# A change to a kernel

A Trainium2 kernel in raw Bass. Each change is traced through the code before it is run; then its result is given, and at the end why.

## The inputs

From the reference program:

~~~python
kernel_name = 'mk_prb_d1_jaxref_r8_9a9192'
~~~

The reference program's inputs, by name, type and shape:

~~~text
L0_attn_x: float32 [8, 1024, 128]
L0_attn_Wq: float32 [16, 128]
L0_attn_bq: float32 [16]
L0_attn_Wk: float32 [16, 128]
L0_attn_bk: float32 [16]
L0_attn_Wv: float32 [128, 128]
L0_attn_bv: float32 [128]
L0_attn_gamma: float32 [1]
L0_ffn_norm_weight: float32 [128]
L0_ffn_router_weight: float32 [16, 128]
L0_ffn_router_bias: float32 [16]
L0_ffn_fc1_weight: float32 [12, 512, 128]
L0_ffn_fc1_bias: float32 [12, 512]
L0_ffn_fc2_weight: float32 [12, 128, 512]
L0_ffn_fc2_bias: float32 [12, 128]
L0_ffn_constant_vectors: float32 [2, 128]
~~~

## The kernel

This version passes the check below. Parts that the changes do not touch are left out, as marked.

~~~python
from contextlib import ExitStack
import concourse.bass as bass
from concourse import mybir
F32 = mybir.dt.float32
BF16 = mybir.dt.bfloat16
I32 = mybir.dt.int32
ALU = mybir.AluOpType
ACT = mybir.ActivationFunctionType
AX = mybir.AxisListType
P = 128
B, M, C = 8, 1024, 128
T = B * M
NT = T // P
TB = M // P
H, DV, DQ = 8, 16, 2
HG = 4
NHG = H // HG
GT = 4
GW = GT * P
HALF = 512
QP = H * DQ
KROW = 64
PROWS = KROW + 3 * QP
NPROD = 3 * 3 * DQ
NROW = NPROD + 1
DIRS = 16
E, E_MLP, FFN = 16, 12, 512
FC = FFN // P
MLP0 = E - E_MLP
CAP = T * 2 // E
SLOTS = E_MLP * CAP
ST = CAP // P
SKIP = float(1 << 20)
EPS = 1e-5
SLOPE = 0.2
C_ID, C_TRI, C_KDIR, C_PDIR, C_RDIR, C_BO = 0, 128, 256, 384, 512, 640
C_DESC, C_SCALE, NCONST = 648, 664, 665
def constants():
    import math
    import numpy as np
    c = np.zeros((P, NCONST), np.float32)
    c[:, C_ID:C_ID + P] = np.eye(P)
    c[:, C_TRI:C_TRI + P] = np.triu(np.ones((P, P)), 1)
    step = 2 * math.pi / DIRS
    for j in range(DIRS):
        u = np.array([math.cos(j * step), math.sin(j * step)])
        before = np.array([math.cos((j - 1) * step), math.sin((j - 1) * step)])
        after = np.array([math.cos((j + 1) * step), math.sin((j + 1) * step)])
        p = np.array([-before[1], before[0]])
        r = np.array([-after[1], after[0]])
        p, r = p / (p @ u), r / (r @ u)
        for h in range(H):
            for d in range(DQ):
                row, col = d * H + h, h * DIRS + j
                c[KROW + row, C_KDIR + col] = u[d]
                c[row, C_PDIR + col] = p[d]
                c[row, C_RDIR + col] = r[d]
            c[h * DIRS + j, C_BO + h] = 1.0
    c[:, C_DESC:C_DESC + E] = E - np.arange(E)
    c[:, C_SCALE] = 1.0
    c[KROW:, C_SCALE] = 1.0 / math.sqrt(DQ)
    return c
def build(nc, x, consts, w_qk, b_qk, w_vr, b_v, r_b, n_w, n_w_row, w1t, b1, w2t, b2, cvec, gamma, out):
    parts_dram = nc.dram_tensor("parts_dram", [2, NROW * H, T], BF16, kind="Internal").ap()
    disp = nc.dram_tensor("disp", [SLOTS, C], F32, kind="Internal").ap()
    eout = nc.dram_tensor("eout", [SLOTS, C], F32, kind="Internal").ap()
    with ExitStack() as ctx:
        def sb(name, shape, dt=F32):
            return ctx.enter_context(nc.sbuf_tensor(name, shape, dt))
        def sem(name):
            return ctx.enter_context(nc.semaphore(name))
        y = sb("y", [P, NT, C])
        xn2 = sb("xn2", [P, NT, C])
        va = sb("va", [P, NT, H, DV + 1])
        cst = sb("cst", [P, NCONST])
        ident = cst[:, C_ID:C_ID + P]
# ... lines 77 to 101 left out
        kz = sb("kz", [P, NHG, HG, M], BF16)
        q1 = sb("q1", [P, NHG, M], BF16)
        q2 = sb("q2", [P, NHG, M], BF16)
        vp = sb("vp", [P, NHG, TB, HG, 32])
        pr = sb("pr", [P, 2, HG, M])
        ot = sb("ot", [P, M])
        rg = sb("rg", [P, TB, HG])
        att = sb("att", [P, TB, HG, DV])
# ... lines 110 to 121 left out
        ef = pr[:, :, :, :].rearrange("p a b m -> p (a b) m")
        hs, dt_, dd, yo = ef[:, 0:4, :], ef[:, 4, :], ef[:, 5:7, :], ef[:, 7, :]
        b2s = pflat[:, 0:2 * C].rearrange("p (u c) -> p u c", c=C)
        g1 = xs[:].rearrange("p u t c -> p (u t) c").rearrange("p (k c2) c -> p k c2 c", c2=2)
        ps = ctx.enter_context(nc.psum_tensor("ps", [P, 8, HALF], F32))
        ps_t, ps_qk, ps_v, ps_ku, ps_p = ps[:, 0, :], ps[:, 1, :], ps[:, 2:4, :], ps[:, 4:6, :], ps[:, 6:8, :]
        ps_s = [ps[:, 0:2, :], ps[:, 2:4, :]]
        ps_acc, ps_o = ps[:, 4:6, :], ps[:, 6:8, :]
        names = ("x_in w_in zero_in const_rdy bns stat_d stat_a stat_rdy xn_rdy tr_rdy xnt_rdy proj_rdy "
                 "v_rdy y_upd hi_rdy rem_rdy mid_rdy lo_rdy xn2_a xn2_rdy v_evac lg_rdy parts_out0 parts_out1 ku_rdy kmax_rdy "
                 "p_rdy hat1_rdy hat_a hat_rdy u_rdy ub_rdy shift_rdy shift_out0 shift_out1 "
                 "half route rpool r_exp cnt_rdy pos_rdy ztile init_rdy kz_init "
                 "ld0 ld1 vp_rdy s1 relu s2 exps pv acc_evac o_rdy rg_rdy att_rdy y_att "
                 "scat staged pool_step carry "
                 "ed0 ed1 etr edt fc1 gel fc2 yo_rdy yo_out gath0 gath1 gath2 gath3 comb final").split()
        S = {n: sem(n) for n in names}
        block = ctx.enter_context(nc.Block())
        DV1 = DV + 1
        NLOAD = 16 * 3 * HG
        GS = 2 * NT
        ONE = 1
        FROM_ONE = ("xnt_rdy v_rdy v_evac lg_rdy kmax_rdy shift_rdy parts_out0 parts_out1 shift_out0 shift_out1 tr_rdy xn2_a "
                    "exps acc_evac att_rdy o_rdy y_att gel yo_rdy yo_out").split()
        PV0 = NHG * TB
        LO0 = 1
        CO0 = 4
        @block.sync
        def _(sp):
            with sp.Fori(0, B) as b:
                sp.dma_start(y[:, bass.ts(b, TB), :],
                             x[bass.ts(b, M), :].rearrange("(t p) c -> p t c", p=P)).then_inc(S["x_in"], 16)
            for dst, src in ((cst[:], consts), (wqk[:], w_qk), (bqk[0:PROWS, :], b_qk), (wvr[:], w_vr),
                             (bvr[:, 0:C], b_v), (rb[:], r_b.partition_broadcast(P)), (nw[:], n_w),
# ... lines 155 to 159 left out
            for hg in range(NHG):
                for g in range(HG):
                    r = 32 * g + NPROD
                    sp.dma_start(kz[r:r + 1, hg, g, :], rowones[:]).then_inc(S["kz_init"], 16)
            for e in range(E_MLP):
                sp.dma_start(disp[e * CAP:(e + 1) * CAP, :].rearrange("(p j) c -> p (j c)", p=P),
                             pr[:, 0, 3, :]).then_inc(S["zero_in"], 16)
            with sp.Fori(0, B) as b:
                for u in range(2):
# ... lines 169 to 180 left out
            for u in range(2):
                sp.wait_ge(S[f"parts_out{u}"], ONE + 64 * B)
                sp.wait_ge(S[f"shift_out{u}"], ONE + 16 * B)
            sp.wait_ge(S["kz_init"], 16 * NHG * HG)
            with sp.Fori(0, B) as b:
                for hg in range(NHG):
                    sp.wait_ge(S["pv"], NHG * TB * b + (hg + 1) * TB)
                    for g in range(HG):
                        h = hg * HG + g
                        tok = bass.ts(b, M)
                        krows = parts_dram[1, :, tok].rearrange("(r h) t -> h r t", h=H)[h]
                        qrows = parts_dram[0, :, tok].rearrange("(r h) t -> h r t", h=H)[h]
                        r = 32 * g
                        sp.dma_start(kz[r:r + NPROD, hg, g, :], krows[0:NPROD, :]).then_inc(S[f"ld{hg}"], 16)
                        sp.dma_start(q1[r:r + NPROD, hg, :], qrows[0:NPROD, :]).then_inc(S[f"ld{hg}"], 16)
                        sp.dma_start(q2[r:r + NROW, hg, :], qrows).then_inc(S[f"ld{hg}"], 16)
            sp.wait_ge(S["y_att"], ONE + NHG * B)
            sp.wait_ge(S["scat"], 16 * GS)
            def load_expert(e, u):
                for dst, src in ((w1[:, (2 * u) * FFN:(2 * u + 1) * FFN], w1t[bass.ds(e, 1), :, :].rearrange("a p f -> p (a f)")),
                                 (w1[:, (2 * u + 1) * FFN:(2 * u + 2) * FFN], w2t[bass.ds(e, 1), :, :].rearrange("a p f -> p (a f)")),
                                 (b1s[:, u, :], b1[bass.ds(e, 1), :, :].rearrange("a p f -> p (a f)")),
                                 (b2s[:, u, :], b2[bass.ds(e, 1), :].partition_broadcast(P)),
                                 (dd[:, u, :], disp[bass.ds(e * CAP, CAP), :].rearrange("(p j) c -> p (j c)", p=P))):
                    sp.dma_start(dst, src).then_inc(S[f"ed{u}"], 16)
            def store_expert(e):
                sp.wait_ge(S["yo_rdy"], ONE + e + 1)
                sp.dma_start(eout[bass.ds(e * CAP, CAP), :].rearrange("(p j) c -> p (j c)", p=P),
                             yo).then_inc(S["yo_out"], 16)
            for u in range(2):
                load_expert(u, u)
# ... lines 212 to 217 left out
            with sp.Fori(0, B) as b:
                sp.wait_ge(S["comb"], CO0 + TB * (b + 1))
                sp.dma_start(out[bass.ts(b, M), :].rearrange("(t p) c -> p t c", p=P),
                             y[:, bass.ts(b, TB), :]).then_inc(S["final"], 16)
            sp.wait_ge(S["final"], 16 * B)
        @block.gpsimd
        def _(pool):
# ... lines 225 to 227 left out
            pool.memset(va[:, :, :, DV:DV1], 1.0)
            pool.memset(vp[:], 0.0).then_inc(S["init_rdy"], 1)
            with pool.Fori(0, B) as b:
                for u in range(2):
# ... lines 232 to 239 left out
                    pool.sem_inc(S["carry"], 1)
# ... lines 241 to 244 left out
                    pool.tensor_tensor(rem[0:PROWS, u, :], v32[0:PROWS, u, :], parts[0:PROWS, u, 0, :],
                                       ALU.subtract).then_inc(S["rem_rdy"], 1)
                    pool.wait_ge(S["mid_rdy"], n + 1)
                    pool.tensor_tensor(parts[0:PROWS, u, 2, :], rem[0:PROWS, u, :], parts[0:PROWS, u, 1, :],
                                       ALU.subtract).then_inc(S["lo_rdy"], 1)
            pool.wait_ge(S["route"], 1)
            with pool.Fori(0, B) as b:
                for hg in range(NHG):
                    pool.wait_ge(S["pv"], NHG * TB * b + (hg + 1) * TB)
                    pool.wait_ge(S["v_evac"], ONE + 2 * B)
                    pool.tensor_copy(vp[:, hg, :, :, 0:DV1],
                                     va[:, bass.ts(b, TB), hg * HG:(hg + 1) * HG, :]).then_inc(S["vp_rdy"], 1)
                pool.wait_ge(S["zero_in"], 16 * E_MLP)
                pool.tensor_copy(xs[:].rearrange("p u t c -> p (u t) c"), xn2[:, bass.ds(b * TB, TB), :])
                pool.tensor_copy(idxs[:], idx[:, :, bass.ds(b * TB, TB)]).then_inc(S["staged"], 1)
                pool.wait_ge(S["staged"], b + 1)
                pool.sem_inc(S["carry"], 1)
                for t in range(TB):
                    for k in range(2):
                        pool.indirect_dma_start(
                            out=disp, out_offset=bass.IndirectOffsetOnAxis(ap=idxs[:, k, t:t + 1], axis=0),
                            in_=xs[:, t // GT, t % GT, :], in_offset=None,
                            bounds_check=SLOTS - 1, oob_is_err=False).then_inc(S["scat"], 16)
                for hg in range(NHG):
                    pool.wait_ge(S["att_rdy"], ONE + NHG * b + hg + 1)
                    pool.wait_ge(S["route"], 1)
                    ys = y[:, bass.ts(b, TB), hg * HG * DV:(hg + 1) * HG * DV]
                    pool.tensor_tensor(ys, ys, att[:, :, :, :].rearrange("p t g d -> p t (g d)"),
                                       ALU.add).then_inc(S["y_att"], 1)
                pool.wait_ge(S["scat"], 16 * 2 * TB * (b + 1))
            with pool.Fori(0, B) as b:
                tiles = bass.ds(b * TB, TB)
                pool.wait_ge(S["scat"], 16 * GS)
                xb, yb = xn2[:, tiles, :], y[:, tiles, :]
                for k in range(3):
                    weight = co[:, 2 + k, tiles].unsqueeze(2).broadcast_to([P, TB, C])
                    what = xb if k == 0 else cv[:, k - 1, :].unsqueeze(1).broadcast_to([P, TB, C])
                    pool.tensor_tensor(xb, what, weight, ALU.mult).then_inc(S["pool_step"], 1)
                    pool.wait_ge(S["pool_step"], 6 * b + 2 * k + 1)
                    pool.sem_inc(S["carry"], 1)
                    pool.tensor_tensor(yb, yb, xb, ALU.add).then_inc(S["pool_step"], 1)
                    pool.wait_ge(S["pool_step"], 6 * b + 2 * k + 2)
                    pool.sem_inc(S["carry"], 1)
            pool.wait_ge(S["yo_out"], ONE + 16 * E_MLP)
            with pool.Fori(0, B) as b:
                pool.tensor_copy(idxs[:], idx[:, :, bass.ds(b * TB, TB)]).then_inc(S["staged"], 1)
                pool.wait_ge(S["staged"], B + b + 1)
                for t in range(TB):
                    k = t % 4
                    pool.wait_ge(S["comb"], TB * b + t + 1)
                    pool.sem_inc(S["carry"], 1)
                    for c in range(2):
                        pool.indirect_dma_start(
                            out=g1[:, k, c, :], out_offset=None, in_=eout,
                            in_offset=bass.IndirectOffsetOnAxis(ap=idxs[:, c, t:t + 1], axis=0),
                            bounds_check=SLOTS - 1, oob_is_err=False).then_inc(S[f"gath{k}"], 16)
                for k in range(4):
                    pool.wait_ge(S[f"gath{k}"], 64 * (b + 1))
        @block.scalar
        def _(act):
# ... lines 305 to 309 left out
            with act.Fori(0, B) as b:
                for u in range(2):
                    n = 2 * b + u
                    act.wait_ge(S["tr_rdy"], ONE + n + 1)
                    act.copy(xnt[:, u, :], ps_t).then_inc(S["xnt_rdy"], 1)
                    act.wait_ge(S["proj_rdy"], n + 1)
                    for half in range(2):
                        last = act.copy(va[:, bass.ds(b * TB + u * GT + 2 * half, 2), :, 0:DV],
                                        ps_v[:, half, :].rearrange("p (t c) -> p t c", t=2)[:, :, 0:C]
                                        .rearrange("p t (h d) -> p t h d", h=H))
                    last.then_inc(S["v_evac"], 1)
                    act.wait_ge(S["v_rdy"], ONE + n + 1)
                    act.wait_ge(S[f"parts_out{u}"], ONE + 64 * b)
                    act.copy(parts[0:PROWS, u, 0, :], v32[0:PROWS, u, :]).then_inc(S["hi_rdy"], 1)
                    act.wait_ge(S["rem_rdy"], n + 1)
                    act.copy(parts[0:PROWS, u, 1, :], rem[0:PROWS, u, :]).then_inc(S["mid_rdy"], 1)
                for u in range(2):
                    n = 2 * b + u
                    act.wait_ge(S["p_rdy"], n + 1)
                    act.copy(hat1[:], ps_p[:, 0, :]).then_inc(S["hat1_rdy"], 1)
                    act.wait_ge(S["u_rdy"], n + 1)
                    act.mul(ub[:], ps_p[0:H, 0, :], -1.0).then_inc(S["ub_rdy"], 1)
            act.wait_ge(S["rpool"], 1)
            act.activation(big[:, 1, :], big[:, 0, :], ACT.Exp).then_inc(S["r_exp"], 1)
            act.wait_ge(S["route"], 1)
            with act.Fori(0, B) as b:
                for n in range(NHG * TB * HG):
                    kc, g = n // HG, n % HG
                    act.wait_ge(S["s2"], b * NHG * TB * HG + n + 1)
                    if g == 0:
                        act.wait_ge(S["pv"], PV0 + NHG * TB * b + kc - 1)
                    act.activation(pr[:, kc % 2, g, :], ps_s[n % 2].rearrange("p a m -> p (a m)"), ACT.Exp,
                                   scale=SLOPE).then_inc(S["exps"], 1)
            with act.Fori(0, E_MLP // 2) as k:
                for u in range(2):
                    e = 2 * k + u
                    for half in range(2):
                        act.wait_ge(S["etr"], 2 * e + half + 1)
                        act.copy(dt_[:, half * HALF:(half + 1) * HALF], ps[:, half, :]).then_inc(S["edt"], 1)
                    for f in range(FC):
                        for half in range(2):
                            n = f * 2 + half
                            act.wait_ge(S["fc1"], 8 * e + n + 1)
                            act.activation(hs[:, f, half * HALF:(half + 1) * HALF], ps[:, 2 + n % 4, :], ACT.Gelu,
                                           bias=b1s[:, u, f:f + 1]).then_inc(S["gel"], 1)
        @block.tensor
        def _(pe):
            pe.sem_inc(S["pv"], PV0)
            pe.wait_ge(S["const_rdy"], 2)
            pe.wait_ge(S["init_rdy"], 1)
            with pe.Fori(0, B) as b:
                for u in range(2):
# ... lines 362 to 364 left out
                    for t in range(GT):
                        last = pe.transpose(ps_t[:, t * P:(t + 1) * P], xs[:, u, t, :], ident)
                    last.then_inc(S["tr_rdy"], 1)
                    pe.wait_ge(S["xnt_rdy"], ONE + n + 1)
                    pe.wait_ge(S["v_rdy"], ONE + n)
                    pe.wait_ge(S["v_evac"], ONE + n)
                    pe.wait_ge(S["lg_rdy"], ONE + n)
                    pe.matmul(ps_qk[0:PROWS, :], wqk[:], xnt[:, u, :], start=True, stop=True)
                    for t in range(GT):
                        o = ps_v[:, t // 2, (t % 2) * 256:(t % 2) * 256 + C + E]
                        pe.matmul(o, xnt[:, u, t * P:(t + 1) * P], wvr[:], start=True, stop=False)
                        last = pe.matmul(o, ones1[:], bvr[:], start=False, stop=True)
                    last.then_inc(S["proj_rdy"], 1)
                    pe.wait_ge(S["hi_rdy"], n + 1)
                    pe.wait_ge(S["kmax_rdy"], ONE + b)
                    pe.matmul(ps_ku[:, u, :], cbf[KROW:KROW + QP, C_KDIR:C_KDIR + P], parts[KROW:KROW + QP, u, 0, :],
                              start=True, stop=True).then_inc(S["ku_rdy"], 1)
                for u in range(2):
                    n = 2 * b + u
                    pe.wait_ge(S["shift_rdy"], ONE + n)
                    pe.matmul(ps_p[:, 0, :], cbf[0:QP, C_PDIR:C_PDIR + P], parts[0:QP, u, 0, :], start=True, stop=True)
                    pe.matmul(ps_p[:, 1, :], cbf[0:QP, C_RDIR:C_RDIR + P], parts[0:QP, u, 0, :], start=True,
                              stop=True).then_inc(S["p_rdy"], 1)
                    pe.wait_ge(S["hat_rdy"], n + 1)
                    pe.matmul(ps_p[0:H, 0, :], cbf[:, C_BO:C_BO + H], hatm[:], start=True,
                              stop=True).then_inc(S["u_rdy"], 1)
            pe.wait_ge(S["cnt_rdy"], 1)
            for half in range(2):
                cols = slice(half * HALF, (half + 1) * HALF)
                pe.matmul(ps[:, half, :], cbf[:, C_TRI:C_TRI + P], cntb[:, 0:1024][:, cols], start=True, stop=False)
                last = pe.matmul(ps[:, half, :], onesb[:], cntb[:, 1024:2048][:, cols], start=False, stop=True)
            last.then_inc(S["pos_rdy"], 1)
            pe.wait_ge(S["route"], 1)
            NS = TB * HG
            with pe.Fori(0, B) as b:
                base = b * NHG * NS
                def scores(n):
                    hg, kc, g = n // NS, n % NS // HG, n % HG
                    if n % NS == 0:
                        pe.wait_ge(S[f"ld{hg}"], NLOAD * (b + 1))
                    if n >= 2:
                        pe.wait_ge(S["exps"], ONE + base + n - 1)
                    else:
                        pe.wait_ge(S["exps"], ONE + base)
                    for half in range(2):
                        last = pe.matmul(ps_s[n % 2][:, half, :], kz[:, hg, g, kc * P:(kc + 1) * P],
                                         q1[:, hg, half * HALF:(half + 1) * HALF], start=True, stop=True)
                    last.then_inc(S["s1"], 1)
                def shifted(n):
                    hg, kc, g = n // NS, n % NS // HG, n % HG
                    pe.wait_ge(S["relu"], base + n + 1)
                    for half in range(2):
                        last = pe.matmul(ps_s[n % 2][:, half, :], kz[:, hg, g, kc * P:(kc + 1) * P],
                                         q2[:, hg, half * HALF:(half + 1) * HALF], start=False, stop=True,
                                         skip_group_check=True)
                    last.then_inc(S["s2"], 1)
                def values(c):
                    hg, kc = c // TB, c % TB
                    pe.wait_ge(S["exps"], ONE + base + HG * (c + 1))
                    if kc == 0:
                        pe.wait_ge(S["vp_rdy"], NHG * b + hg + 1)
                        pe.wait_ge(S["acc_evac"], ONE + NHG * b + hg)
                    for half in range(2):
                        for g in range(HG):
                            last = pe.matmul(ps_acc[32 * g:32 * g + 32, half, :], vp[:, hg, kc, g, :],
                                             pr[:, c % 2, g, half * HALF:(half + 1) * HALF],
                                             start=(kc == 0), stop=(kc == TB - 1), tile_position=(0, 32 * g))
                    last.then_inc(S["pv"], 1)
                def turn(hg):
                    pe.wait_ge(S["acc_evac"], ONE + NHG * b + hg + 1)
                    pe.wait_ge(S["att_rdy"], ONE + NHG * b + hg)
                    for t in range(TB):
                        last = pe.transpose(ps_o[:, t // 4, (t % 4) * P:(t % 4 + 1) * P], ot[:, t * P:(t + 1) * P],
                                            ident)
                    last.then_inc(S["o_rdy"], 1)
                N = NHG * NS
                scores(0)
                for n in range(N):
                    if n + 1 < N:
                        scores(n + 1)
                    shifted(n)
                    if n % HG == 1 and n > HG:
                        values(n // HG - 1)
                    if n == NS + 4:
                        turn(0)
                values(NHG * TB - 1)
                turn(1)
            pe.wait_ge(S["y_att"], ONE + NHG * B)
            with pe.Fori(0, E_MLP // 2) as k:
                for u in range(2):
                    e = 2 * k + u
                    pe.wait_ge(S[f"ed{u}"], 80 * (k + 1))
                    for half in range(2):
                        for t in range(4):
                            j = half * 4 + t
                            last = pe.transpose(ps[:, half, t * P:(t + 1) * P], dd[:, u, j * P:(j + 1) * P], ident)
                        last.then_inc(S["etr"], 1)
                    pe.wait_ge(S["edt"], 2 * (e + 1))
                    pe.wait_ge(S["gel"], ONE + 8 * e)
                    for f in range(FC):
                        for half in range(2):
                            n = f * 2 + half
                            if n >= 4:
                                pe.wait_ge(S["gel"], ONE + 8 * e + n - 3)
                            pe.matmul(ps[:, 2 + n % 4, :], w1[:, 2 * u * FFN + f * P:2 * u * FFN + (f + 1) * P],
                                      dt_[:, half * HALF:(half + 1) * HALF], start=True, stop=True
                                      ).then_inc(S["fc1"], 1)
                    pe.wait_ge(S["gel"], ONE + 8 * (e + 1))
                    pe.wait_ge(S["yo_rdy"], ONE + e)
                    for j in range(ST):
                        o = ps[:, 6 + j // 4, (j % 4) * P:(j % 4 + 1) * P]
                        for f in range(FC):
                            last = pe.matmul(o, hs[:, f, j * P:(j + 1) * P],
                                             w1[:, (2 * u + 1) * FFN + f * P:(2 * u + 1) * FFN + (f + 1) * P],
                                             start=(f == 0), stop=(f == FC - 1))
                    last.then_inc(S["fc2"], 1)
        @block.vector
        def _(dve):
            step = [0]
            stat = S["bns"]
            def link(ins):
                step[0] += 1
                ins.then_inc(stat, 1)
                dve.wait_ge(stat, step[0])
# ... lines 489 to 494 left out
            dve.memset(q1[:].rearrange("p a m -> p (a m)").bitcast(F32), 0.0)
            dve.memset(q2[:].rearrange("p a m -> p (a m)").bitcast(F32), 0.0).then_inc(S["ztile"], 1)
            dve.memset(pr[:, 0, 3, :], 0.0).then_inc(S["ztile"], 1)
            dve.wait_ge(S["w_in"], 16 * 10)
            dve.tensor_copy(cbf[:], cst[:, 0:C_DESC]).then_inc(S["const_rdy"], 1)
# ... lines 500 to 502 left out
            with dve.Fori(0, B) as b:
                for t in range(TB):
                    last = dve.bn_stats(bst[:, bass.ds(b * TB + t, 1), :].rearrange("p a s -> p (a s)"),
                                        y[:, bass.ds(b * TB + t, 1), :].rearrange("p a c -> p (a c)"))
                last.then_inc(stat, 1)
            step[0] = B
            dve.wait_ge(stat, B)
# ... lines 510 to 516 left out
            link(dve.scalar_tensor_tensor(out=var, in0=s6, scalar=0.25, in1=var, op0=ALU.mult, op1=ALU.add))
            dve.tensor_scalar(s4, var, EPS, None, ALU.add).then_inc(S["stat_d"], 1)
            dve.wait_ge(S["stat_a"], 1)
            link(dve.reciprocal(rstd, rstd))
# ... lines 521 to 565 left out
            def per_tile(v):
                return v.unsqueeze(2).broadcast_to([P, NT, E])
            descb = desc.unsqueeze(1).broadcast_to([P, NT, E])
            dve.wait_ge(S["zero_in"], 16 * E_MLP)
            for u in range(2):
                dve.wait_ge(S[f"parts_out{u}"], ONE + 64 * B)
# ... lines 572 to 596 left out
            link(dve.tensor_copy(cntb[:, 0:1024], pr[:, 1, 2, :]))
            dve.tensor_tensor(cntb[:, 1024:2048], incl, pr[:, 1, 2, :], ALU.subtract).then_inc(S["cnt_rdy"], 1)
            dve.wait_ge(S["pos_rdy"], 1)
            pos = ps[:, 0:2, :].rearrange("p a m -> p (a m)").rearrange("p (e t) -> p t e", t=NT)
# ... lines 601 to 620 left out
            for n in range(3):
# ... lines 622 to 625 left out
                                              op1=ALU.mult))
                last = dve.tensor_tensor(co[:, 2 + n, :], sm[10], sm[11], ALU.add)
                if n < 2:
                    link(last)
            last.then_inc(S["route"], 1)
            dve.wait_ge(S["route"], 1)
            NS = TB * HG
            def finish(b, hg):
                m = NHG * b + hg
                dve.wait_ge(S["o_rdy"], ONE + m + 1)
                dve.wait_ge(S["y_att"], ONE + m)
                o3 = ps_o.rearrange("p a (t g c) -> p (a t) g c", g=HG, c=32)
                dve.reciprocal(rg[:], o3[:, :, :, DV]).then_inc(S["rg_rdy"], 1)
                dve.wait_ge(S["rg_rdy"], 2 * m + 1)
                dve.tensor_scalar(rg[:], rg[:], gam[:, 0:1], None, ALU.mult).then_inc(S["rg_rdy"], 1)
                dve.wait_ge(S["rg_rdy"], 2 * m + 2)
                for t in range(TB):
                    last = dve.tensor_tensor(att[:, t, :, :], o3[:, t, :, 0:DV],
                                             rg[:, t, :].unsqueeze(2).broadcast_to([P, HG, DV]), ALU.mult)
                last.then_inc(S["att_rdy"], 1)
            with dve.Fori(0, B) as b:
                base = b * NHG * NS
                def evacuate(hg):
                    dve.wait_ge(S["pv"], PV0 + NHG * TB * b + (hg + 1) * TB)
                    dve.wait_ge(S["o_rdy"], ONE + NHG * b + hg)
                    dve.tensor_copy(ot[:], ps_acc.rearrange("p a m -> p (a m)")).then_inc(S["acc_evac"], 1)
                for n in range(NHG * NS):
                    dve.wait_ge(S["s1"], base + n + 1)
                    s = ps_s[n % 2].rearrange("p a m -> p (a m)")
                    dve.tensor_scalar(s, s, 0.0, 1.0 / SLOPE - 1.0, ALU.max, ALU.mult).then_inc(S["relu"], 1)
                    if n == NS + 3:
                        evacuate(0)
                    if n == NS + 7:
                        finish(b, 0)
                evacuate(1)
                finish(b, 1)
            with dve.Fori(0, E_MLP // 2) as k:
                for u in range(2):
                    e = 2 * k + u
                    dve.wait_ge(S["fc2"], e + 1)
                    dve.wait_ge(S["yo_out"], ONE + 16 * e)
                    dve.tensor_tensor(yo.rearrange("p (j c) -> p j c", c=C),
                                      ps[:, 6:8, :].rearrange("p a (j c) -> p (a j) c", c=C),
                                      b2s[:, u, :].unsqueeze(1).broadcast_to([P, ST, C]), ALU.add
                                      ).then_inc(S["yo_rdy"], 1)
            dve.wait_ge(S["pool_step"], 6 * B)
            with dve.Fori(0, NT // 4) as q:
                for k in range(4):
# ... lines 674 to 676 left out
                    dve.scalar_tensor_tensor(out=yt, in0=g1[:, k, 0, :], scalar=co[:, 0, tt], in1=yt, op0=ALU.mult,
                                             op1=ALU.add).then_inc(S["half"], 1)
                    dve.wait_ge(S["half"], 4 * q + k + 1)
                    dve.scalar_tensor_tensor(out=yt, in0=g1[:, k, 1, :], scalar=co[:, 1, tt], in1=yt, op0=ALU.mult,
                                             op1=ALU.add).then_inc(S["comb"], 1)
_INS = ("x", "consts", "w_qk", "b_qk", "w_vr", "b_v", "r_b", "n_w", "n_w_row", "w1t", "b1", "w2t", "b2", "cvec",
        "gamma")
def layouts(i):
# ... lines 685 to 688 left out
    for n, width in (("W", C), ("b", 1)):
        r = np.zeros((PROWS, width), np.float32)
        r[0:3 * QP] = np.tile(q[n], (3, 1))
        r[KROW:] = np.tile(k[n], (3, 1))
# ... lines 693 to 710 left out
def kernel(**inputs):
# ... lines 712 to 717 left out
    for name in _INS:
        v = np.ascontiguousarray(laid[name])
        arrays[f"in_{name}"] = v
        args.append(nc.dram_tensor(f"in_{name}", v.shape, mybir.dt.from_np(v.dtype), kind="ExternalInput").ap())
    out = nc.dram_tensor("out", [T, C], F32, kind="ExternalOutput").ap()
# ... lines 723 to 726 left out
~~~

## The check

Each version is built for the chip and then run in the instruction-level simulator with its race detector on. The run must end, and the outputs must be finite and agree with the reference within bounds. A version can fail by a data race, a semaphore race, a deadlock, NaN or inf, wrong values, a read of memory that it has not written, or a refusal by the build. The simulator fills memory that was never written with NaN and refuses most reads of bytes that still belong to an earlier tile.

## Change 1, to the kernel above

~~~diff
--- before.py
+++ after.py
@@ -33,6 +33,12 @@
 SKIP = float(1 << 20)
 EPS = 1e-5
 SLOPE = 0.2
+NS = TB * HG
+NU = NHG * NS
+NJ = NU + NHG
+RING = 3
+VLAG = 5
+TURN = 8
 C_ID, C_TRI, C_KDIR, C_PDIR, C_RDIR, C_BO = 0, 128, 256, 384, 512, 640
 C_DESC, C_SCALE, NCONST = 648, 664, 665
 def constants():
@@ -125,8 +131,8 @@
         g1 = xs[:].rearrange("p u t c -> p (u t) c").rearrange("p (k c2) c -> p k c2 c", c2=2)
         ps = ctx.enter_context(nc.psum_tensor("ps", [P, 8, HALF], F32))
         ps_t, ps_qk, ps_v, ps_ku, ps_p = ps[:, 0, :], ps[:, 1, :], ps[:, 2:4, :], ps[:, 4:6, :], ps[:, 6:8, :]
-        ps_s = [ps[:, 0:2, :], ps[:, 2:4, :]]
-        ps_acc, ps_o = ps[:, 4:6, :], ps[:, 6:8, :]
+        ring = [ps[:, 2 * k:2 * k + 2, :] for k in range(RING)]
+        ps_acc = ps[:, 6:8, :]
         names = ("x_in w_in zero_in const_rdy bns stat_d stat_a stat_rdy xn_rdy tr_rdy xnt_rdy proj_rdy "
                  "v_rdy y_upd hi_rdy rem_rdy mid_rdy lo_rdy xn2_a xn2_rdy v_evac lg_rdy parts_out0 parts_out1 ku_rdy kmax_rdy "
                  "p_rdy hat1_rdy hat_a hat_rdy u_rdy ub_rdy shift_rdy shift_out0 shift_out1 "
@@ -139,10 +145,13 @@
         DV1 = DV + 1
         NLOAD = 16 * 3 * HG
         GS = 2 * NT
+        def unit_job(n):
+            return n + (n >= TURN) + (n >= NS + TURN)
+        UNIT_AT = {unit_job(n): n for n in range(NU)}
         ONE = 1
         FROM_ONE = ("xnt_rdy v_rdy v_evac lg_rdy kmax_rdy shift_rdy parts_out0 parts_out1 shift_out0 shift_out1 tr_rdy xn2_a "
-                    "exps acc_evac att_rdy o_rdy y_att gel yo_rdy yo_out").split()
-        PV0 = NHG * TB
+                    "gel yo_rdy yo_out").split()
+        PV0 = NU
         LO0 = 1
         CO0 = 4
         @block.sync
@@ -184,7 +193,7 @@
             sp.wait_ge(S["kz_init"], 16 * NHG * HG)
             with sp.Fori(0, B) as b:
                 for hg in range(NHG):
-                    sp.wait_ge(S["pv"], NHG * TB * b + (hg + 1) * TB)
+                    sp.wait_ge(S["pv"], NU * b + (hg + 1) * NS)
                     for g in range(HG):
                         h = hg * HG + g
                         tok = bass.ts(b, M)
@@ -194,7 +203,7 @@
                         sp.dma_start(kz[r:r + NPROD, hg, g, :], krows[0:NPROD, :]).then_inc(S[f"ld{hg}"], 16)
                         sp.dma_start(q1[r:r + NPROD, hg, :], qrows[0:NPROD, :]).then_inc(S[f"ld{hg}"], 16)
                         sp.dma_start(q2[r:r + NROW, hg, :], qrows).then_inc(S[f"ld{hg}"], 16)
-            sp.wait_ge(S["y_att"], ONE + NHG * B)
+            sp.wait_ge(S["y_att"], NHG * B)
             sp.wait_ge(S["scat"], 16 * GS)
             def load_expert(e, u):
                 for dst, src in ((w1[:, (2 * u) * FFN:(2 * u + 1) * FFN], w1t[bass.ds(e, 1), :, :].rearrange("a p f -> p (a f)")),
@@ -248,13 +257,20 @@
                     pool.tensor_tensor(parts[0:PROWS, u, 2, :], rem[0:PROWS, u, :], parts[0:PROWS, u, 1, :],
                                        ALU.subtract).then_inc(S["lo_rdy"], 1)
             pool.wait_ge(S["route"], 1)
-            with pool.Fori(0, B) as b:
-                for hg in range(NHG):
-                    pool.wait_ge(S["pv"], NHG * TB * b + (hg + 1) * TB)
-                    pool.wait_ge(S["v_evac"], ONE + 2 * B)
-                    pool.tensor_copy(vp[:, hg, :, :, 0:DV1],
-                                     va[:, bass.ts(b, TB), hg * HG:(hg + 1) * HG, :]).then_inc(S["vp_rdy"], 1)
-                pool.wait_ge(S["zero_in"], 16 * E_MLP)
+            pool.wait_ge(S["v_evac"], ONE + 2 * B)
+            pool.wait_ge(S["zero_in"], 16 * E_MLP)
+            def value_rows(b, hg):
+                pool.wait_ge(S["pv"], NU * b + (hg + 1) * NS)
+                pool.tensor_copy(vp[:, hg, :, :, 0:DV1],
+                                 va[:, bass.ts(b, TB), hg * HG:(hg + 1) * HG, :]).then_inc(S["vp_rdy"], 1)
+            def add_attention(b, hg):
+                pool.wait_ge(S["att_rdy"], NHG * b + hg + 1)
+                pool.sem_inc(S["carry"], 1)
+                ys = y[:, bass.ts(b, TB), hg * HG * DV:(hg + 1) * HG * DV]
+                pool.tensor_tensor(ys, ys, att[:, :, :, :].rearrange("p t g d -> p t (g d)"),
+                                   ALU.add).then_inc(S["y_att"], 1)
+            def sequence(b, last):
+                value_rows(b, 1)
                 pool.tensor_copy(xs[:].rearrange("p u t c -> p (u t) c"), xn2[:, bass.ds(b * TB, TB), :])
                 pool.tensor_copy(idxs[:], idx[:, :, bass.ds(b * TB, TB)]).then_inc(S["staged"], 1)
                 pool.wait_ge(S["staged"], b + 1)
@@ -265,13 +281,15 @@
                             out=disp, out_offset=bass.IndirectOffsetOnAxis(ap=idxs[:, k, t:t + 1], axis=0),
                             in_=xs[:, t // GT, t % GT, :], in_offset=None,
                             bounds_check=SLOTS - 1, oob_is_err=False).then_inc(S["scat"], 16)
-                for hg in range(NHG):
-                    pool.wait_ge(S["att_rdy"], ONE + NHG * b + hg + 1)
-                    pool.wait_ge(S["route"], 1)
-                    ys = y[:, bass.ts(b, TB), hg * HG * DV:(hg + 1) * HG * DV]
-                    pool.tensor_tensor(ys, ys, att[:, :, :, :].rearrange("p t g d -> p t (g d)"),
-                                       ALU.add).then_inc(S["y_att"], 1)
+                add_attention(b, 0)
+                if not last:
+                    value_rows(b + 1, 0)
                 pool.wait_ge(S["scat"], 16 * 2 * TB * (b + 1))
+                add_attention(b, 1)
+            value_rows(0, 0)
+            with pool.Fori(0, B - 1) as b:
+                sequence(b, False)
+            sequence(B - 1, True)
             with pool.Fori(0, B) as b:
                 tiles = bass.ds(b * TB, TB)
                 pool.wait_ge(S["scat"], 16 * GS)
@@ -332,14 +350,26 @@
             act.wait_ge(S["rpool"], 1)
             act.activation(big[:, 1, :], big[:, 0, :], ACT.Exp).then_inc(S["r_exp"], 1)
             act.wait_ge(S["route"], 1)
-            with act.Fori(0, B) as b:
-                for n in range(NHG * TB * HG):
+            def evacuate(b, hg, half):
+                act.wait_ge(S["pv"], PV0 + NU * b + NS * hg + NS - 4 + 2 * (half + 1))
+                if not (isinstance(b, int) and NHG * b + hg < 1):
+                    act.wait_ge(S["o_rdy"], NHG * b + hg)
+                act.copy(ot[:, half * HALF:(half + 1) * HALF], ps_acc[:, half, :]).then_inc(S["acc_evac"], 1)
+            def sequence(b, first):
+                for n in range(NU):
                     kc, g = n // HG, n % HG
-                    act.wait_ge(S["s2"], b * NHG * TB * HG + n + 1)
+                    if n % NS in (2, 4) and not (first and n < NS):
+                        evacuate(b - (n < NS), (n // NS + 1) % NHG, n % NS // 2 - 1)
+                    act.wait_ge(S["s2"], NU * b + n + 1)
                     if g == 0:
-                        act.wait_ge(S["pv"], PV0 + NHG * TB * b + kc - 1)
-                    act.activation(pr[:, kc % 2, g, :], ps_s[n % 2].rearrange("p a m -> p (a m)"), ACT.Exp,
-                                   scale=SLOPE).then_inc(S["exps"], 1)
+                        act.wait_ge(S["pv"], PV0 + NU * b + HG * (kc - 1))
+                    act.activation(pr[:, kc % 2, g, :], ring[unit_job(n) % RING].rearrange("p a m -> p (a m)"),
+                                   ACT.Exp, scale=SLOPE).then_inc(S["exps"], 1)
+            sequence(0, True)
+            with act.Fori(1, B) as b:
+                sequence(b, False)
+            for half in range(2):
+                evacuate(B - 1, NHG - 1, half)
             with act.Fori(0, E_MLP // 2) as k:
                 for u in range(2):
                     e = 2 * k + u
@@ -395,61 +425,81 @@
                 last = pe.matmul(ps[:, half, :], onesb[:], cntb[:, 1024:2048][:, cols], start=False, stop=True)
             last.then_inc(S["pos_rdy"], 1)
             pe.wait_ge(S["route"], 1)
-            NS = TB * HG
-            with pe.Fori(0, B) as b:
-                base = b * NHG * NS
-                def scores(n):
-                    hg, kc, g = n // NS, n % NS // HG, n % HG
-                    if n % NS == 0:
-                        pe.wait_ge(S[f"ld{hg}"], NLOAD * (b + 1))
-                    if n >= 2:
-                        pe.wait_ge(S["exps"], ONE + base + n - 1)
-                    else:
-                        pe.wait_ge(S["exps"], ONE + base)
-                    for half in range(2):
-                        last = pe.matmul(ps_s[n % 2][:, half, :], kz[:, hg, g, kc * P:(kc + 1) * P],
-                                         q1[:, hg, half * HALF:(half + 1) * HALF], start=True, stop=True)
-                    last.then_inc(S["s1"], 1)
-                def shifted(n):
-                    hg, kc, g = n // NS, n % NS // HG, n % HG
-                    pe.wait_ge(S["relu"], base + n + 1)
-                    for half in range(2):
-                        last = pe.matmul(ps_s[n % 2][:, half, :], kz[:, hg, g, kc * P:(kc + 1) * P],
-                                         q2[:, hg, half * HALF:(half + 1) * HALF], start=False, stop=True,
-                                         skip_group_check=True)
-                    last.then_inc(S["s2"], 1)
-                def values(c):
-                    hg, kc = c // TB, c % TB
-                    pe.wait_ge(S["exps"], ONE + base + HG * (c + 1))
-                    if kc == 0:
-                        pe.wait_ge(S["vp_rdy"], NHG * b + hg + 1)
-                        pe.wait_ge(S["acc_evac"], ONE + NHG * b + hg)
-                    for half in range(2):
-                        for g in range(HG):
-                            last = pe.matmul(ps_acc[32 * g:32 * g + 32, half, :], vp[:, hg, kc, g, :],
-                                             pr[:, c % 2, g, half * HALF:(half + 1) * HALF],
-                                             start=(kc == 0), stop=(kc == TB - 1), tile_position=(0, 32 * g))
-                    last.then_inc(S["pv"], 1)
-                def turn(hg):
-                    pe.wait_ge(S["acc_evac"], ONE + NHG * b + hg + 1)
-                    pe.wait_ge(S["att_rdy"], ONE + NHG * b + hg)
-                    for t in range(TB):
-                        last = pe.transpose(ps_o[:, t // 4, (t % 4) * P:(t % 4 + 1) * P], ot[:, t * P:(t + 1) * P],
-                                            ident)
-                    last.then_inc(S["o_rdy"], 1)
-                N = NHG * NS
-                scores(0)
-                for n in range(N):
-                    if n + 1 < N:
-                        scores(n + 1)
-                    shifted(n)
-                    if n % HG == 1 and n > HG:
-                        values(n // HG - 1)
-                    if n == NS + 4:
-                        turn(0)
-                values(NHG * TB - 1)
-                turn(1)
-            pe.wait_ge(S["y_att"], ONE + NHG * B)
+            def slot(b, j):
+                before, jj = (b, j - RING) if j >= RING else (b - 1, NJ + j - RING)
+                if not (isinstance(before, int) and before < 0):
+                    if jj in UNIT_AT:
+                        pe.wait_ge(S["exps"], NU * before + UNIT_AT[jj] + 1)
+                    elif jj > NJ // NHG:
+                        pe.wait_ge(S["att_rdy"], NHG * before + 1)
+                    elif not (isinstance(before, int) and before < 1):
+                        pe.wait_ge(S["att_rdy"], NHG * before)
+                return ring[j % RING]
+            def scores(b, n):
+                hg, kc, g = n // NS, n % NS // HG, n % HG
+                if n % NS == 0:
+                    pe.wait_ge(S[f"ld{hg}"], NLOAD * (b + 1))
+                s = slot(b, unit_job(n))
+                for half in range(2):
+                    last = pe.matmul(s[:, half, :], kz[:, hg, g, kc * P:(kc + 1) * P],
+                                     q1[:, hg, half * HALF:(half + 1) * HALF], start=True, stop=True)
+                last.then_inc(S["s1"], 1)
+            def shifted(b, n):
+                hg, kc, g = n // NS, n % NS // HG, n % HG
+                pe.wait_ge(S["relu"], NU * b + n + 1)
+                s = ring[unit_job(n) % RING]
+                for half in range(2):
+                    last = pe.matmul(s[:, half, :], kz[:, hg, g, kc * P:(kc + 1) * P],
+                                     q2[:, hg, half * HALF:(half + 1) * HALF], start=False, stop=True,
+                                     skip_group_check=True)
+                last.then_inc(S["s2"], 1)
+            def values(b, n):
+                if n % 2:
+                    return
+                c, half = n // HG, n % HG // 2
+                hg, kc = c // TB, c % TB
+                if half == 0:
+                    pe.wait_ge(S["exps"], NU * b + HG * (c + 1))
+                if kc == 0:
+                    pe.wait_ge(S["vp_rdy"], NHG * b + hg + 1)
+                    m = 2 * NHG * b + 2 * hg - 1 + half
+                    if not (isinstance(m, int) and m <= 0):
+                        pe.wait_ge(S["acc_evac"], m)
+                for g in range(HG):
+                    last = pe.matmul(ps_acc[32 * g:32 * g + 32, half, :], vp[:, hg, kc, g, :],
+                                     pr[:, c % 2, g, half * HALF:(half + 1) * HALF],
+                                     start=(kc == 0), stop=(kc == TB - 1), tile_position=(0, 32 * g))
+                last.then_inc(S["pv"], 2)
+            def turn(b, hg, j, jb):
+                pe.wait_ge(S["acc_evac"], 2 * (NHG * b + hg + 1))
+                s = slot(jb, j)
+                for t in range(TB):
+                    last = pe.transpose(s[:, t // 4, (t % 4) * P:(t % 4 + 1) * P], ot[:, t * P:(t + 1) * P], ident)
+                last.then_inc(S["o_rdy"], 1)
+            def sequence(b, first, last):
+                for n in range(NU):
+                    if n + 1 == TURN and not first:
+                        turn(b - 1, 1, unit_job(TURN) - 1, b)
+                    if n + 1 == NS + TURN:
+                        turn(b, 0, unit_job(NS + TURN) - 1, b)
+                    if n + 1 < NU:
+                        scores(b, n + 1)
+                    elif not last:
+                        scores(b + 1, 0)
+                    if n >= VLAG:
+                        values(b, n - VLAG)
+                    elif not first:
+                        values(b - 1, NU + n - VLAG)
+                    shifted(b, n)
+            scores(0, 0)
+            sequence(0, True, False)
+            with pe.Fori(1, B - 1) as b:
+                sequence(b, False, False)
+            sequence(B - 1, False, True)
+            for n in range(NU - VLAG, NU):
+                values(B - 1, n)
+            turn(B - 1, 1, TURN, B)
+            pe.wait_ge(S["y_att"], NHG * B)
             with pe.Fori(0, E_MLP // 2) as k:
                 for u in range(2):
                     e = 2 * k + u
@@ -629,36 +679,31 @@
                     link(last)
             last.then_inc(S["route"], 1)
             dve.wait_ge(S["route"], 1)
-            NS = TB * HG
-            def finish(b, hg):
+            def finish(b, hg, j):
                 m = NHG * b + hg
-                dve.wait_ge(S["o_rdy"], ONE + m + 1)
-                dve.wait_ge(S["y_att"], ONE + m)
-                o3 = ps_o.rearrange("p a (t g c) -> p (a t) g c", g=HG, c=32)
+                dve.wait_ge(S["o_rdy"], m + 1)
+                o3 = ring[j % RING].rearrange("p a (t g c) -> p (a t) g c", g=HG, c=32)
                 dve.reciprocal(rg[:], o3[:, :, :, DV]).then_inc(S["rg_rdy"], 1)
                 dve.wait_ge(S["rg_rdy"], 2 * m + 1)
                 dve.tensor_scalar(rg[:], rg[:], gam[:, 0:1], None, ALU.mult).then_inc(S["rg_rdy"], 1)
                 dve.wait_ge(S["rg_rdy"], 2 * m + 2)
-                for t in range(TB):
-                    last = dve.tensor_tensor(att[:, t, :, :], o3[:, t, :, 0:DV],
-                                             rg[:, t, :].unsqueeze(2).broadcast_to([P, HG, DV]), ALU.mult)
-                last.then_inc(S["att_rdy"], 1)
-            with dve.Fori(0, B) as b:
-                base = b * NHG * NS
-                def evacuate(hg):
-                    dve.wait_ge(S["pv"], PV0 + NHG * TB * b + (hg + 1) * TB)
-                    dve.wait_ge(S["o_rdy"], ONE + NHG * b + hg)
-                    dve.tensor_copy(ot[:], ps_acc.rearrange("p a m -> p (a m)")).then_inc(S["acc_evac"], 1)
-                for n in range(NHG * NS):
-                    dve.wait_ge(S["s1"], base + n + 1)
-                    s = ps_s[n % 2].rearrange("p a m -> p (a m)")
+                if not (isinstance(m, int) and m == 0):
+                    dve.wait_ge(S["y_att"], m)
+                dve.tensor_tensor(att[:], o3[:, :, :, 0:DV], rg[:].unsqueeze(3).broadcast_to([P, TB, HG, DV]),
+                                  ALU.mult).then_inc(S["att_rdy"], 1)
+            def sequence(b, first):
+                for n in range(NU):
+                    if n == TURN and not first:
+                        finish(b - 1, 1, unit_job(TURN) - 1)
+                    if n == NS + TURN:
+                        finish(b, 0, unit_job(NS + TURN) - 1)
+                    dve.wait_ge(S["s1"], NU * b + n + 1)
+                    s = ring[unit_job(n) % RING].rearrange("p a m -> p (a m)")
                     dve.tensor_scalar(s, s, 0.0, 1.0 / SLOPE - 1.0, ALU.max, ALU.mult).then_inc(S["relu"], 1)
-                    if n == NS + 3:
-                        evacuate(0)
-                    if n == NS + 7:
-                        finish(b, 0)
-                evacuate(1)
-                finish(b, 1)
+            sequence(0, True)
+            with dve.Fori(1, B) as b:
+                sequence(b, False)
+            finish(B - 1, 1, TURN)
             with dve.Fori(0, E_MLP // 2) as k:
                 for u in range(2):
                     e = 2 * k + u
~~~

### Trace

1. The diff, in order.
 - Constants: NS=32, NU=64, NJ=66, RING=3, VLAG=5, TURN=8.
 - PSUM: `ring` is banks 0-1, 2-3, 4-5; `ps_acc` moves to banks 6-7; `ps_o` goes.
 - `unit_job`, `UNIT_AT`; `exps acc_evac att_rdy o_rdy y_att` leave FROM_ONE; PV0 becomes 64.
 - sync: `pv` thresholds are rescaled, `y_att` loses ONE.
 - gpsimd: `value_rows`, `add_attention`, first and last sequences peeled (`vp`, `att`, `y`, `vp_rdy`, `y_att`).
 - scalar: takes over `evacuate` of `ps_acc` into `ot` in halves (`acc_evac`).
 - tensor: `slot`, `scores`, `shifted`, `values`, `turn`, and a tail after the loops.
 - vector: `finish` reads a ring slot, one `tensor_tensor` writes all of `att`, a `finish` tail.

2. Job numbers. `unit_job(n)` is n for 0..7, n+1 for 8..39, n+2 for 40..63. Jobs 8 and 41 are therefore free for turns, and the last unit is job 65. `unit_job(TURN) - 1` is 8 and `unit_job(NS + TURN) - 1` is 41. NJ=66 is a multiple of 3, so slot numbering stays continuous from one b to the next.

3. Is a ring slot free when it is reused in mid-run? For b=1, job 8 has jj=5, so the wait is `exps >= 64+6`; `shifted(1, 5)` was issued before the turn at n=7. Job 11 (unit 10) has jj=8, which is not above 33, so it waits `att_rdy >= 2b`, the count after `finish(b-1, 1)`. Job 44 has jj=41 and waits `att_rdy >= 2b+1`. For b=0 there is no job 8 and job 11 skips its wait. Its slot's previous user is job 5, and unit 9 (job 10) has already waited for job 7, `exps >= 8`. That earlier wait covers unit 5. At j=0 of b=1, jj=63 is unit 61, with `exps >= 62`. These all hold.

4. Does `pv` still mean what its waiters need? Each half-chunk adds 2, each chunk 4, each b 64. Scalar waits for `PV0 + NU * b + HG * (kc - 1)` before writing `pr[:, kc % 2]`, which is the end of chunk kc-2. Sync and gpsimd wait `NU * b + (hg + 1) * NS`; with 64 preloaded this is the end of the previous b's same hg. `then_inc(S["pv"], 2)` is new. The Trainium skill's main page states that compute semaphores increment by 1, while the printed code also uses `pe.sem_inc(S["pv"], PV0)`. Whether a builder refuses 2 on a matmul is not shown, so a small risk of refusal stays.

5. Evacuation. At n=34 scalar runs `evacuate(b, 0, 0)` and waits `pv` at PV0+64b+30, which is `values(b, 28)`, issued at tensor n=33. At n=36 it waits for 32, from `values(b, 30)` at tensor n=35. Neither tensor step needs exp 34 or 36: `scores(b, 36)` is job 37 and needs job 34, unit 33. The restart in bank 6, `values(b, 32)`, waits `acc_evac >= 4b+1`; bank 7 waits 4b+2. For hg=0 the thresholds are 4b-1 and 4b. Scalar reads bank 6 while tensor writes bank 7. The skill's PSUM page places collisions within one bank and quadrant, so there is none here. `ot` is protected by `o_rdy >= 2b+hg`; the one skip, m=0, has no earlier turn that reads it.

6. Mid-run turns. `turn(b-1, 1, 8, b)` at n=7 waits `acc_evac >= 4b`, reached at scalar n=4, whose `pv` came at tensor n=3. Vector's `finish` at n=8 comes after the relu of unit 7, which `shifted(b, 7)` needs. `turn(b, 0, 41, b)` at n=39 waits `acc_evac >= 4b+2`, reached at scalar n=36. No cycle here.

7. Gpsimd. The order is `value_rows(0,0)`, `value_rows(b,1)`, scatter, attention 0, `value_rows(b+1,0)`, attention 1. `vp_rdy` counts 1, 2, 3, matching `NHG * b + hg + 1`. `value_rows(b+1,0)` waits `pv >= 64(b+1)+32`, which is reached at tensor n=35 of b. `finish(b-1,1)` needs `y_att >= 2b-1`, which `add_attention(b-1,0)` gives before gpsimd blocks on anything later.

8. Vector operands. `o3[:, :, :, 0:DV]` is [128,8,4,16]; the a and t steps merge (512 = 4×128), leaving three free dimensions. Only that input is in PSUM; `rg` and `att` are in SBUF. The reciprocal now overwrites `rg` before the `y_att` wait. Could the previous multiply still be reading it? Tensor waits for that finish's `att_rdy` at job 44 or 11, and vector then waits for `s1` of those units, so the overwrite is ordered.

9. The tail, with real numbers. After the last `sequence(7, False, True)` tensor issues `values(7, 59..63)`; 60 and 62 act. `exps >= 512` is reached, `pv` arrives, and scalar's two closing `evacuate` calls lift `acc_evac` to 32. Then comes `turn(B - 1, 1, TURN, B)`. Its first wait is `2 * (2*7 + 1 + 1)` = 32, met. Next is `slot(8, 8)`: since 8 >= RING, `before, jj = (b, j - RING)` gives before=8, jj=5. `before < 0` is false, and 5 is in `UNIT_AT`, so the line executed is `pe.wait_ge(S["exps"], NU * before + UNIT_AT[jj] + 1)`, or `exps >= 512 + 5 + 1 = 518`.

10. Can `exps` reach 518? Its only increment in the printed attention code is scalar's `ACT.Exp`, once per unit: 8 × 64 = 512. `exps` is no longer in FROM_ONE, and even an initial one would give 513. The expert phase on scalar increments `edt` and `gel`. Units 0..5 of a ninth sequence do not exist, yet this wait asks for them. Tensor stops there for good.

11. Who follows? The transposes are not issued, so `o_rdy` stays at 15 and vector's closing `finish(B - 1, 1, TURN)` waits for 16. `att_rdy` stays at 15, gpsimd's `add_attention(7, 1)` waits for 16, `y_att` stays at 15, and sync and tensor wait for 16. Scalar stops at `etr`. No engine can supply the missing increments.

12. Weighing. The wait for 518 against at most 512 is reached on every schedule and hangs all engines. The increment of 2 is only a possible refusal, and no race was found before the tail. The forecast is a hang at the final turn, after the eighth sequence.

Verdict before the run: it deadlocks (chance of passing: 3 in 100).

### Result

The version deadlocked.

~~~text
DeadlockException: Deadlock detected!
simulate(): machine quiescent with 24 timeline(s) still parked — deadlock:
  core 0 I-1430: parked on SemWait { wait: SyncWait { sync_type: semaphore, id: 163, ant_name: Some("etr"), wait_mode: sem_ge_reg, wait_value: None, wait_reg: Some("Activation_tmp_1427") }, receive_overhead_ns: 8 }
  core 0 I-282: parked on SemWait { wait: SyncWait { sync_type: semaphore, id: 156, ant_name: Some("y_att"), wait_mode: sem_ge_imm, wait_value: Some(16), wait_reg: None }, receive_overhead_ns: 0 }
  core 0 I-3434: parked on SemWait { wait: SyncWait { sync_type: semaphore, id: 150, ant_name: Some("exps"), wait_mode: sem_ge_imm, wait_value: Some(518), wait_reg: None }, receive_overhead_ns: 29 }
[cut]
~~~

## Trying a fix

Steps 9 and 10 already found this fault: I-3434, parked on `exps` at 518, is the final turn's `slot(B, TURN)`. The y_att 16 and etr waits follow from it. The tail needs job 0, whose predecessor exists, in both `turn` and `finish`.

~~~diff
--- before.py
+++ after.py
@@ -499,5 +499,5 @@
             for n in range(NU - VLAG, NU):
                 values(B - 1, n)
-            turn(B - 1, 1, TURN, B)
+            turn(B - 1, 1, 0, B)
             pe.wait_ge(S["y_att"], NHG * B)
             with pe.Fori(0, E_MLP // 2) as k:
@@ -704,5 +704,5 @@
             with dve.Fori(1, B) as b:
                 sequence(b, False)
-            finish(B - 1, 1, TURN)
+            finish(B - 1, 1, 0)
             with dve.Fori(0, E_MLP // 2) as k:
                 for u in range(2):
~~~

`slot(8, 0)` gives before 7 and jj 63, which is unit 61, so the wait becomes `exps >= 510` of 512. That exp was the last use of `ring[0]`, and `finish` now reads the same slot. `o_rdy`, `att_rdy` and `y_att` can then reach 16. No count or space changes. The remaining risk is a race report that the deadlock hid; the orderings traced up to the tail make that unlikely. Chance of passing: 88 in 100.

The patched version passed the check.

The run confirms the forecast: the deadlock is gone, and the check reports no race behind it; the patched version was not run on a chip. The patch cures the fault. The new wait adds no ordering, since `values(B - 1, 60)` has already waited for all 512 units before the final turn asks for 510. Both edits belong together, as `finish` must read the slot that `turn` fills; neither was tested alone.

## Why change 1 failed

The rule that decides the case comes from the code's arithmetic: a wait for at least a count can end only if the increments in the program can reach that count.

Before the change, the turn wrote `ps_o`, which had banks 6 and 7 to itself during the attention loop. It waited only for `acc_evac` and `att_rdy`, and for the last sequence earlier work could meet both.

A chip would be harmed too (not run): the Trainium skill's page on debugging hangs names unsatisfiable semaphore waits as a usual cause.

The trace in hindsight. The forecast was right and the cause is the real one. Steps 9 and 10 decided it, and both hold. Step 11 is false in "sync and tensor wait for 16": tensor is parked on `exps` at 518 and never reaches its `y_att` wait; only sync reaches its `y_att` wait for 16. Step 1 is also wrong where it says that gpsimd has "first and last sequences peeled": only the last sequence is peeled there, by `sequence(B - 1, True)`, and `value_rows(0, 0)` is moved ahead of the loop. That does not bear on the fault. The doubt left open in step 4, a refusal of `then_inc(S["pv"], 2)`, is settled for this build: the program was built and simulated, and the patched version passes with that increment unchanged.

To carry over. When a loop's last work is peeled into a tail and reuses a helper that derives its wait from an iteration index, put the tail's arguments in and compare the threshold with the total the semaphore can reach.
